# A change to a kernel

A Trainium2 kernel in Tile. Each change is traced through the code before it is run; then its result is given, and at the end why.

## The inputs

From the reference program:

~~~python
kernel_name = 'mk_prb_d2_jaxref_r4_7aa8d6'
~~~

The reference program's inputs, by name, type and shape:

~~~text
L0_attn_x: float32 [2, 2048, 256]
L0_attn_w_qkv: float32 [256, 768]
L0_attn_w_out: float32 [256, 256]
L0_ffn_w1: float32 [1024, 256]
L0_ffn_b1: float32 [1024]
L0_ffn_w2: float32 [256, 1024]
L0_ffn_b2: float32 [256]
L1_attn_time_mix_k: float32 [256]
L1_attn_time_mix_v: float32 [256]
L1_attn_time_mix_r: float32 [256]
L1_attn_W_k: float32 [256, 256]
L1_attn_W_v: float32 [256, 256]
L1_attn_W_r: float32 [256, 256]
L1_attn_W_o: float32 [256, 256]
L1_attn_time_decay: float32 [256]
L1_attn_time_first: float32 [256]
L1_ffn_router: float32 [256, 8]
L1_ffn_experts_gate: float32 [8, 256, 128]
L1_ffn_experts_up: float32 [8, 256, 128]
L1_ffn_experts_down: float32 [8, 128, 256]
L1_ffn_shared_gate: float32 [256, 256]
L1_ffn_shared_up: float32 [256, 256]
L1_ffn_shared_down: float32 [256, 256]
~~~

## The kernel

This version passes the check below. Parts that the changes do not touch are left out, as marked.

~~~python
from collections import deque
from contextlib import ExitStack
import numpy as np
import concourse.bass as bass
import concourse.tile as tile
from concourse import bass_isa, mybir
from concourse._compat import with_exitstack
from concourse.masks import make_identity
F32 = mybir.dt.float32
F32R = mybir.dt.float32r
F16 = mybir.dt.float16
I32 = mybir.dt.int32
U32 = mybir.dt.uint32
AF = mybir.ActivationFunctionType
ALU = mybir.AluOpType
AX = mybir.AxisListType
PSUM = bass.MemoryType.PSUM
DRAM = bass.MemoryType.DRAM
B, T, C = 2, 2048, 256
NH, HD = 16, 16
HID = 1024
NE = 8
ED = 128
P = 128
CH = 512
NT = CH // P
NCHUNK = B * T // CH
CT = 256
N2 = CT // P
CPB = T // CH
VW = NH * 17 + 15
EPS = 1e-5
NEG = -3.0e38
BOUND = 31.0
LAG = 2
PACE = 560.0
GROUPS = [(0, 4), (4, 7), (7, 8)]
PEQ = mybir.EngineType.PE
SPQ = mybir.EngineType.SP
INPUTS = [
# ... lines 41 to 46 left out
class Layer:
    def __init__(self, tc, io, out, ctx):
        self.tc, self.nc, self.io, self.out, self.ctx = tc, tc.nc, io, out, ctx
        self.V, self.S, self.G, self.PE = tc.nc.vector, tc.nc.scalar, tc.nc.gpsimd, tc.nc.tensor
        pool = lambda n, b, **k: ctx.enter_context(tc.tile_pool(name=n, bufs=b, **k))
        self.cp = pool("const", 1)
        self.sm = pool("small", 2)
        self.psS = pool("psS", 2, space=PSUM)
        self.psPV = pool("psPV", 1, space=PSUM)
        self.psM = pool("psM", 3, space=PSUM)
        self.dr = pool("dr", 1, space=DRAM)
    def mtile(self, name, dt=F32):
        n = CH if dt == F32 else 2 * CH
        return self.psM.tile([P, n], dt, tag="m", name=name)
    def const(self, name, shape, dt=F32):
        return self.cp.tile(shape, dt, tag=name, name=name)
    def setup(self):
        V, G, c, dr = self.V, self.G, self.const, self.dr
        self.id32 = c("id32", [P, P])
# ... lines 66 to 69 left out
        G.iota(self.iota, pattern=[[1, NE]], base=0, channel_multiplier=0, allow_small_or_imprecise_dtypes=True)
        self.iot = c("iot", [P, 40])
        G.iota(self.iot, pattern=[[1, 40]], base=0, channel_multiplier=0, allow_small_or_imprecise_dtypes=True)
# ... lines 73 to 77 left out
        self.xd = [dr.tile([CH, 2 * C], F16, name=f"xd{k}") for k in range(NCHUNK)]
        self.rd = [dr.tile([CH, C], F32, name=f"rd{k}") for k in range(NCHUNK)]
        self.x1d = [dr.tile([CH, C], F32, name=f"x1d{k}") for k in range(NCHUNK)]
        self.x2d = [dr.tile([CH, C], F32, name=f"x2d{k}") for k in range(NCHUNK)]
        self.cap = [CH * (b - a) for a, b in GROUPS]
        self.ntl = [-(-((2 * n + NE * (P - 1)) // P) // 2) * 2 for n in self.cap]
        self.xsd = [dr.tile([NE * (n + P), 2 * C], F16, name=f"xsd{k}") for k, n in enumerate(self.cap)]
        self.yd = [dr.tile([n * P, C], F32, name=f"yd{k}") for k, n in enumerate(self.ntl)]
    def col(self):
        self.nsc += 1
        return self.sc[:, self.nsc - 1 : self.nsc]
    def amax(self, i, src):
        V = self.V
        t = self.sm.tile([P, 1], F32, tag="am1", name="am1")
        V.tensor_reduce(t, src, AX.XY if len(src.shape) == 3 else AX.X, ALU.max, apply_absolute_value=True)
        V.tensor_tensor(self.am[:, i : i + 1], self.am[:, i : i + 1], t, ALU.max)
    def allmax(self, a, b):
        self.G.partition_all_reduce(self.amr[:, a:b], self.am[:, a:b], P, bass_isa.ReduceOp.absmax)
    def pow2(self, src):
        V = self.V
        e, r = self.col(), self.col()
        V.tensor_scalar(e, src, 1e-30, None, ALU.max)
        V.tensor_single_scalar(e.bitcast(I32), e.bitcast(I32), 0x7F800000, ALU.bitwise_and)
        V.reciprocal(r, e)
        return e, r
    def mulc(self, k, *xs):
        o = self.col()
        if len(xs) == 1:
            self.V.tensor_scalar(o, xs[0], k, None, ALU.mult)
        else:
            self.V.tensor_scalar(o, xs[0], xs[1], k, ALU.mult, ALU.mult)
            for x in xs[2:]:
                self.V.tensor_tensor(o, o, x, ALU.mult)
        return o
    def split(self, hi, lo, src, s, eng=None):
        if eng is self.S:
            self.S.activation(hi, src, AF.Copy, scale=s)
        elif eng is self.G:
            self.G.tensor_scalar(hi, src, s, 1.0, ALU.mult, ALU.mult)
        else:
            self.V.tensor_scalar(hi, src, s, None, ALU.mult)
        self.V.scalar_tensor_tensor(lo, src, s, hi, ALU.mult, ALU.subtract)
    def weights_a(self, st, p0):
        nc, V, S, G, PE, io, c = self.nc, self.V, self.S, self.G, self.PE, self.io, self.const
        w1 = st.tile([P, 8, C], F32, name="w1")
        nc.sync.dma_start(w1, io["L0_ffn_w1"].rearrange("(u p) d -> p u d", p=P))
        w2 = st.tile([P, 2, HID], F32, name="w2")
# ... lines 125 to 127 left out
        self.b2 = p0.tile([P, C], F32, name="b2")
        nc.sync.dma_start(self.b2, io["L0_ffn_b2"].partition_broadcast(P))
        wq = st.tile([P, 2, 3 * C], F32, name="wq")
        nc.sync.dma_start(wq, io["L0_attn_w_qkv"].rearrange("(u p) d -> p u d", p=P))
        id16 = st.tile([P, P], F16, name="id16")
        V.tensor_copy(id16, self.id32)
        s1 = st.tile([P, 8, C], F16, name="s1")
        S.activation(s1, w1, AF.Sign)
        s2 = st.tile([P, 2, HID], F16, name="s2")
        S.activation(s2, w2, AF.Sign)
        self.s1T = p0.tile([P, 2, HID], F16, name="s1T")
        self.s2T = p0.tile([P, 8, C], F16, name="s2T")
        for cc in range(2):
# ... lines 141 to 145 left out
        V.tensor_reduce(self.al1, w1, AX.X, ALU.add, apply_absolute_value=True)
        V.tensor_scalar(self.al1, self.al1, 1.0 / C, None, ALU.mult)
        al2 = c("al2", [P, 2])
        V.tensor_reduce(al2, w2, AX.X, ALU.add, apply_absolute_value=True)
# ... lines 150 to 162 left out
        self.sh = self.mulc(2.0**14, rh)
        V.tensor_scalar(al2, al2, self.mulc(2.0**-14 / HID, eh), None, ALU.mult)
        al2d = self.dr.tile([2, P], F32, name="al2d")
        nc.sync.dma_start(al2d.rearrange("u p -> p u"), al2)
        self.al2b = p0.tile([P, C], F32, name="al2b")
        nc.sync.dma_start(self.al2b, al2d.rearrange("u p -> (u p)").partition_broadcast(P))
        self.e0, self.r0 = self.pow2(self.amr[:, 2:3])
# ... lines 170 to 175 left out
    def weights_b(self, st):
        nc, V, S, G, PE, io, c = self.nc, self.V, self.S, self.G, self.PE, self.io, self.const
        wo = st.tile([P, 2, C], F32, name="wo")
# ... lines 179 to 186 left out
        W = {}
        for n in "kvro":
            W[n] = st.tile([P, 2, C], F32, name=f"W{n}")
# ... lines 190 to 192 left out
        gu = st.tile([P, NE + 2, 2, 2 * ED], F32, name="gu")
# ... lines 194 to 200 left out
        dn = st.tile([P, NE + 2, C], F32, name="dn")
# ... lines 202 to 206 left out
        om = self.sm.tile([P, 6], F32, tag="om", name="om")
# ... lines 208 to 222 left out
        self.ou = self.mulc(2.0**-17, self.e0, e1)
# ... lines 224 to 233 left out
        self.gts = self.mulc(2.0**-12, e3)
        e4, r4 = self.pow2(m(8))
        ws4 = self.mulc(2.0**11, r4)
        self.fu = self.mulc(2.0**-8, e3, e3, e4)
# ... lines 238 to 255 left out
        self.gu = c("guw", [P, NE + 2, 2, 2, 2 * ED], F16)
        self.dn = c("dnw", [P, NE + 2, 2, C], F16)
# ... lines 258 to 261 left out
    def layernorm(self, x, xn, name):
        V, G, wk = self.V, self.G, self.sm
        n = x.shape[1]
        st = wk.tile([P, n, 6], F32, tag="lnst", name=f"st{name}")
        mv = wk.tile([P, n, 2], F32, tag="lnmv", name=f"mv{name}")
        rs = wk.tile([P, n], F32, tag="lnrs", name=f"rs{name}")
# ... lines 268 to 272 left out
        for t in range(n):
            V.tensor_scalar(xn[:, t], x[:, t], mv[:, t, 0:1], rs[:, t : t + 1], ALU.subtract, ALU.mult)
    def halves(self, xhl, xn):
        self.S.copy(xhl[:, :, 0:C], xn)
        self.V.tensor_tensor(xhl[:, :, C:], xn, xhl[:, :, 0:C], ALU.subtract)
    def mm3(self, out, lh, ll, rh, rl, start, stop, **k):
        n = len(lh)
        seq = [(lh[i], rh[i]) for i in range(n)] + [(ll[i], rh[i]) for i in range(n)] + [(lh[i], rl[i]) for i in range(n)]
        for i, (a, b) in enumerate(seq):
            self.PE.matmul(out, a, b, start=start and i == 0, stop=stop and i == len(seq) - 1, **k)
    def prepare(self, c, xp):
        nc, V, G = self.nc, self.V, self.G
        x = xp.tile([P, NT, C], F32, tag="x", name=f"x{c}", bufs=3)
        nc.sync.dma_start(x, self.io["L0_attn_x"].flatten_outer_dims()[c * CH : (c + 1) * CH].rearrange("(t p) d -> p t d", p=P))
        xn = xp.tile([P, NT, C], F32, tag="xn", name=f"xn{c}", bufs=1)
        self.layernorm(x, xn, f"a{c}")
        xhl = xp.tile([P, NT, 2 * C], F16, tag="xhl", name=f"xhl{c}")
        self.halves(xhl, xn)
        xT = xp.tile([P, 4, CH], F16, tag="xT", name=f"xT{c}")
# ... lines 292 to 296 left out
        self.s0[c] = (x, xT, xp.tile([P, 8, 2, CH], F16, tag="h", name=f"h{c}"))
    def ffn_in(self, c, u, xp):
        S, PE = self.S, self.PE
        _, xT, h = self.s0[c]
        if u % 2 == 0:
            self.psh = self.psS.tile([P, 2, CH], F32, tag="s", name=f"psh{c}_{u}")
        ps = self.psh[:, u % 2]
        for k in range(4):
            PE.matmul(ps, self.s1T[:, k % 2, u * P : (u + 1) * P], xT[:, k], start=k == 0, stop=k == 3)
        hf = xp.tile([P, CH], F32, tag="hf", name=f"hf{c}_{u}", bufs=3)
        S.activation(hf, ps, AF.Gelu, bias=self.b1[:, u : u + 1], scale=self.al1[:, u : u + 1])
        self.split(h[:, u, 0], h[:, u, 1], hf, self.sh, self.G)
    def ffn_out(self, c, t, xp):
        V, G, PE = self.V, self.G, self.PE
        x, _, h = self.s0[c]
        ps = self.mtile(f"psr{c}_{t}")[:, 0:C]
        for u in range(8):
            for hl in range(2):
                PE.matmul(ps, h[:, u, hl, t * P : (t + 1) * P], self.s2T[:, u], start=u == 0 and hl == 0, stop=u == 7 and hl == 1)
        r = xp.tile([P, C], F32, tag="r", name=f"r{c}_{t}")
        V.tensor_tensor(r, ps, self.al2b, ALU.mult)
        G.tensor_tensor(r, r, x[:, t], ALU.add)
        self.nc.sync.dma_start(self.rd[c][t * P : (t + 1) * P], r)
    def stageA(self, c):
        nc, V, S, G, PE, wk = self.nc, self.V, self.S, self.G, self.PE, self.wk
        i = c % CPB
        ex = self.exact
        SD = F32 if ex else F16
        npk = 1 if ex else 2
        kTs, vs = [], []
        qT = [wk.tile([P, npk, CH], SD, tag="qT", name=f"qT{c}_{g}", bufs=6) for g in range(4)]
        xTs = {}
        def load(t):
            xTs[t] = wk.tile([P, 4, P], F16, tag="xTa", name=f"xTa{c}_{t}", bufs=2)
            nc.sync.dma_start_transpose(xTs[t], self.xd[c][t * P : (t + 1) * P])
        load(0)
        yield 0
        for t in range(NT):
# ... lines 335 to 338 left out
            kT = self.kv.tile([P, 4 * npk, P], SD, tag="kT", name=f"kT{nm}")
            v = self.kv.tile([P, VW], F32, tag="v", name=f"v{nm}")
# ... lines 341 to 352 left out
            ra = wk.tile([P, CH], F32, tag="ra", name=f"ra{nm}", bufs=1)
            rb = wk.tile([P, CH], F32, tag="rb", name=f"rb{nm}", bufs=1)
# ... lines 355 to 359 left out
            rot = wk.tile([P, CH], F32, tag="rot", name=f"rot{nm}", bufs=2)
# ... lines 361 to 366 left out
            else:
                S.activation(ra, rot, AF.Square)
                n2 = self.sm.tile([P, 2 * NH], F32, tag="n2", name=f"n2{nm}")
                V.tensor_reduce(n2, ra.rearrange("p (h e) -> p h e", e=16), AX.X, ALU.add)
                kr = self.sm.tile([P, NH], F32, tag="kr", name=f"kr{nm}")
# ... lines 372 to 384 left out
                bd = self.sm.tile([P, NH], F32, tag="bd", name=f"bd{nm}")
# ... lines 386 to 393 left out
        self.kTs[c], self.vs[c], self.qTs[c] = kTs, vs, qT
    def exact_rows(self, c, t, rq, rk, qT, kT, kTs):
        V, S, PE, wk = self.V, self.S, self.PE, self.wk
        nm = f"{c}_{t}"
# ... lines 398 to 401 left out
        V.tensor_copy(ks[:, :, 0:16], rk)
        def turn(src, dsts, w):
            ps = self.mtile(f"psx{nm}_{w}")
            for g in range(4):
                PE.transpose(ps[:, g * P : (g + 1) * P], src[:, 4 * g : 4 * g + 4, :].rearrange("p a b -> p (a b)"), self.id32)
            for g, dst in enumerate(dsts):
                V.tensor_copy(dst, ps[:, g * P : (g + 1) * P])
# ... lines 409 to 411 left out
        tiles = [x for cc in range(c - c % CPB, c) for x in self.kTs[cc]] + kTs + [kT]
        m = self.sm.tile([P, NH, CPB + 1], F32, tag="xm", name=f"xm{nm}")
        V.memset(m, NEG)
        for h in range(NH):
# ... lines 416 to 425 left out
            ra = wk.tile([P, P], F32, tag="ra", name=f"xd{nm}_{h}", bufs=1)
# ... lines 427 to 429 left out
        V.tensor_scalar(qs[:, :, 16:17], qs[:, :, 16:17], -1.0, None, ALU.mult)
        turn(qs, q, 2)
    def scores(self, c, g, j, a):
        V, S, G, PE, wk = self.V, self.S, self.G, self.PE, self.wk
        i, c0 = c % CPB, c - c % CPB
        qT, kT = self.qTs[c], self.kTs[c0 + j // NT][j % NT]
        q0 = max(0, j - i * NT) * P
        pr = 2 * g + a
        s = self.psS.tile([P, 2, CH], F32, tag="s", name=f"s{c}_{g}_{j}_{a}")
        for b in range(2):
            r, n, m = (slice(64 * a + 32 * b, 64 * a + 32 * b + 32), g, 0) if self.exact else (slice(64 * b, 64 * b + 64), pr, a)
            PE.matmul(s[:, b, q0:], kT[r, n, :], qT[g][r, m, q0:], start=True, stop=True)
        if self.exact and j >= i * NT:
            sd = s[:, :, q0 : q0 + P]
            V.tensor_tensor(sd, sd, self.maskT.unsqueeze(1).to_broadcast([P, 2, P]), ALU.add)
        p = wk.tile([P, 2, CH], F32, tag="p", name=f"p{c}_{g}_{j}_{a}", bufs=3)
        S.activation(p[:, :, q0:], s[:, :, q0:], AF.Exp)
        if j >= i * NT:
            pd = p[:, :, q0 : q0 + P]
            G.affine_select(pd, pd, pattern=[[0, 2], [1, P]], compare_op=ALU.is_ge, fill=0.0, base=0, channel_multiplier=-1)
        return p
    def weigh(self, c, g, j, a, p):
        V, PE, wk = self.V, self.PE, self.wk
        i, c0 = c % CPB, c - c % CPB
        nk = (i + 1) * NT
        v = self.vs[c0 + j // NT][j % NT]
        q0 = max(0, j - i * NT) * P
        if j == 0 and a == 0:
            self.pv = self.psPV.tile([P, CH], F32, tag="pv", name=f"pv{c}_{g}")
            if g == 0:
                self.o = wk.tile([P, NT, C], F32, tag="o", name=f"o{c}", bufs=1)
        pv, o = self.pv, self.o
        for b in range(2):
            h, r = 4 * g + 2 * a + b, 64 * a + 32 * b
            PE.matmul(pv[r : r + 32, q0:], v[:, 17 * h : 17 * h + 32], p[:, b, q0:], start=j == 0, stop=j == nk - 1, skip_group_check=True)
        if j < nk - 1 or a == 0:
            return
        oT = wk.tile([P, CH], F32, tag="oT", name=f"oT{c}_{g}", bufs=1)
        V.tensor_copy(oT, pv)
        ps = self.mtile(f"pso{c}_{g}")
        for t in range(NT):
            PE.transpose(ps[:, t * P : (t + 1) * P], oT[:, t * P : (t + 1) * P], self.id32)
        p4 = ps.rearrange("p (t h e) -> p t h e", t=NT, e=32)
        rc = self.sm.tile([P, NT, 4], F32, tag="rc", name=f"rc{c}_{g}")
        V.tensor_scalar(rc, p4[:, :, :, 16], 1e-30, None, ALU.max)
        V.reciprocal(rc, rc)
        for t in range(NT):
            V.tensor_tensor(
                o[:, t, 64 * g : 64 * g + 64].rearrange("p (h e) -> p h e", e=16), p4[:, t, :, 0:16],
                rc[:, t].unsqueeze(2).to_broadcast([P, 4, 16]), ALU.mult,
            )
    def stageC(self, c, o):
        nc, V, S, PE, wk = self.nc, self.V, self.S, self.PE, self.wk
        for t in range(NT):
            r = wk.tile([P, C], F32, tag="r0", name=f"r0{c}_{t}", bufs=2)
            nc.sync.dma_start(r, self.rd[c][t * P : (t + 1) * P])
            oT = wk.tile([P, 2, 2 * P], F16, tag="oTs", name=f"oTs{c}_{t}", bufs=1)
            ps = self.mtile(f"psoc{c}_{t}")
            for cc in range(2):
                PE.transpose(ps[:, cc * P : (cc + 1) * P], o[:, t, cc * P : (cc + 1) * P], self.id32)
            self.split(oT[:, 0], oT[:, 1], ps[:, 0:C], self.so, S)
            yield 250
            ps = self.mtile(f"psx1{c}_{t}")[:, 0:C]
            f = lambda hl: [oT[:, hl, cc * P : (cc + 1) * P] for cc in range(2)]
            w = lambda hl: [self.wo[:, hl, cc] for cc in range(2)]
            self.mm3(ps, f(0), f(1), w(0), w(1), True, True)
            V.scalar_tensor_tensor(r, ps, self.ou, r, ALU.mult, ALU.add)
            nc.sync.dma_start(self.x1d[c][t * P : (t + 1) * P], r)
            yield 650
    def stageD(self, c, hf):
        nc, V, S, G, PE, wk = self.nc, self.V, self.S, self.G, self.PE, self.wk
        first = c % CPB == 0 and hf == 0
        nm = f"{c}_{hf}"
        grp = next(k for k, (a, b) in enumerate(GROUPS) if a <= c < b)
        cap, SR = self.cap[grp], self.cap[grp] + P
        n0 = (c - GROUPS[grp][0]) * NT + hf * N2
        t2 = lambda tag, shape=(P, 2, CT), dt=F32, bufs=1: wk.tile(list(shape), dt, tag=tag, name=f"{tag}{nm}", bufs=bufs)
        small = lambda n, sh, dt=F32: self.sm.tile(sh, dt, tag=n, name=f"{n}{nm}")
        rows = slice(hf * CT, (hf + 1) * CT)
        x1 = t2("x1", (P, N2, C))
        nc.sync.dma_start(x1, self.x1d[c][rows].rearrange("(t p) d -> p t d", p=P))
        if n0 == 0:
            V.memset(self.cnt, 0.0)
        if first:
            V.memset(self.carry, 0.0)
            V.memset(self.carry[:, 0, :], NEG)
        yield 0
        xn = t2("xn2", (P, N2, C))
        self.layernorm(x1, xn, f"b{nm}")
        xhl = t2("xhl2", (P, N2, 2 * C), F16)
        self.halves(xhl, xn)
        xT = t2("xT2", (P, 4, CT), F16)
# ... lines 522 to 535 left out
        mx, pb, sm = small("rmx", [P, N2]), small("rpb", [P, N2, NE]), small("rsm", [P, N2])
# ... lines 537 to 544 left out
        m8, i8 = small("rm8", [P, N2, 8]), small("ri8", [P, N2, 8], U32)
        for t in range(N2):
            V.max(m8[:, t], pb[:, t])
            V.max_index(i8[:, t], m8[:, t], pb[:, t])
        tl = slice(n0, n0 + N2)
        ei, cf, rk = self.ei[:, tl], self.cf[:, tl], self.rk[:, tl]
        V.tensor_copy(ei, i8[:, :, 0:2])
        V.tensor_scalar(ei, ei, 7.0, None, ALU.min)
        V.tensor_copy(cf, m8[:, :, 0:2])
        oh = small("roh", [P, N2 * 2, NE])
        ef = ei.rearrange("p t k -> p (t k)").unsqueeze(2).to_broadcast([P, N2 * 2, NE])
        V.tensor_tensor(oh, self.iota.unsqueeze(1).to_broadcast([P, N2 * 2, NE]), ef, ALU.is_equal)
        oa = small("roa", [P, N2, NE], F16)
        o4 = oh.rearrange("p (t k) e -> p t k e", k=2)
        V.tensor_tensor(oa, o4[:, :, 0], o4[:, :, 1], ALU.add)
        yield 0
        ps = self.mtile(f"psrk{nm}")
        for m, mat in enumerate((self.below, self.ones)):
            PE.matmul(ps[:, m * N2 * NE : (m + 1) * N2 * NE], mat, oa.rearrange("p t e -> p (t e)"), start=True, stop=True)
        rr = small("rrr", [P, N2, NE])
        for t in range(N2):
            V.tensor_tensor(rr[:, t], ps[:, t * NE : (t + 1) * NE], self.cnt, ALU.add)
            V.tensor_tensor(self.cnt, self.cnt, ps[:, (N2 + t) * NE : (N2 + t + 1) * NE], ALU.add)
        for t in range(N2):
            V.tensor_tensor(o4[:, t], o4[:, t], rr[:, t].unsqueeze(1).to_broadcast([P, 2, NE]), ALU.mult)
        V.tensor_reduce(rk.rearrange("p t k -> p (t k)"), oh, AX.X, ALU.add)
        V.tensor_scalar(rk, rk, float(cap - 1), None, ALU.min)
        po = small("rpo", [P, N2 * 2], I32)
        V.scalar_tensor_tensor(po, ei.rearrange("p t k -> p (t k)"), float(SR), rk.rearrange("p t k -> p (t k)"), ALU.mult, ALU.add)
        for t in range(N2):
            for k in range(2):
                G.indirect_dma_start(self.xsd[grp], bass.IndirectOffsetOnAxis(ap=po[:, 2 * t + k : 2 * t + k + 1], axis=0), xhl[:, t], None)
# ... lines 577 to 582 left out
        for m, (n, dst) in enumerate((("k", kS), ("v", vS), ("r", eR))):
            ms = wk.tile([P, 2, 2, CT], F16, tag="ms", name=f"ms{nm}{n}", bufs=2)
            mf = wk.tile([P, 2, CT], F32, tag="so", name=f"mf{nm}{n}", bufs=1)
# ... lines 586 to 606 left out
        po = Pt[:, :, 0:CT]
# ... lines 608 to 617 left out
        S.activation(sn, sn, AF.Exp, scale=-1.0)
# ... lines 619 to 625 left out
        S.activation(d1, d1, AF.Exp, scale=-1.0)
# ... lines 627 to 649 left out
        th = t2("kS")
        S.activation(f(th), pg[0], AF.Tanh, scale=self.gts)
# ... lines 652 to 654 left out
        hT = t2("ms", (P, 2, 2, CT), F16, 2)
# ... lines 656 to 658 left out
        for t in range(N2):
            tok = slice(t * P, (t + 1) * P)
            a = acc[:, t * C : (t + 1) * C]
            self.mm3(a, [hT[:, 0, u, tok] for u in range(2)], [hT[:, 1, u, tok] for u in range(2)], [self.dn[:, NE + u, 0] for u in range(2)], [self.dn[:, NE + u, 1] for u in range(2)], t == 0, False, skip_group_check=True)
            self.mm3(a, [yh[:, u, tok] for u in range(2)], [yl[:, u, tok] for u in range(2)], [self.wyo[:, 0, u] for u in range(2)], [self.wyo[:, 1, u] for u in range(2)], False, True, skip_group_check=True)
        V.scalar_tensor_tensor(f(xn), acc, self.fu, f(x1), ALU.mult, ALU.add)
        nc.sync.dma_start(self.x2d[c][rows].rearrange("(t p) d -> p t d", p=P), xn)
        yield 2600
    def stageE(self, grp):
        nc, V, S, G, PE, wk = self.nc, self.V, self.S, self.G, self.PE, self.wk
        cap, SR, ntl = self.cap[grp], self.cap[grp] + P, self.ntl[grp]
        nt = cap // P
        one = lambda n, sh, dt=F32: self.cp.tile(sh, dt, tag=n, name=f"{n}{grp}{self.exact}")
# ... lines 672 to 687 left out
        of, oi = one("eof", [P, 40]), one("eoi", [P, 40], I32)
# ... lines 689 to 700 left out
        _, at = nc.values_load_multi_w_load_instructions(ti[0:1, 0:NE], engines=[SPQ], min_val=0, max_val=NE * SR - P)
# ... lines 702 to 705 left out
        ei = self.ei[:, 0:nt].rearrange("p t k -> p (t k)")
# ... lines 707 to 711 left out
        cf = one(f"ecf{grp}", [P, nt * 2])
        V.tensor_copy(cf, self.cf[:, 0:nt].rearrange("p t k -> p (t k)"))
        yield 0
        xs = {}
        def load(i):
            if i % 8 == 0:
                n = min(8, ntl - i)
                _, self.off = nc.values_load_multi_w_load_instructions(oi[0:1, i : i + n], engines=[SPQ], min_val=0, max_val=NE * SR - P)
            xs[i] = wk.tile([P, 4, P], F16, tag="xe", name=f"xe{grp}_{i}", bufs=4)
            nc.sync.dma_start_transpose(xs[i], self.xsd[grp][bass.ds(self.off[i % 8], P), :])
# ... lines 722 to 724 left out
        hs = None
        for i in range(0, ntl + 2, 2):
            if i < ntl:
# ... lines 728 to 733 left out
                ps = self.mtile(f"pse{grp}_{i}")
                p4 = ps.rearrange("p (t k n) -> p t k n", t=2, k=2)
                ids = [self.eid[(i + t) % 8] for t in range(2)]
                for t in range(2):
                    x = xs.pop(i + t)
                    for k in range(2):
                        w = lambda hl: [self.gu[:, bass.ds(ids[t], 1), hl, cc, k * ED : (k + 1) * ED].rearrange("p a b -> p (a b)") for cc in range(2)]
                        self.mm3(p4[:, t, k], w(0), w(1), [x[:, cc] for cc in range(2)], [x[:, 2 + cc] for cc in range(2)], True, True)
                th = wk.tile([P, 2, P], F32, tag="eth", name=f"eth{grp}_{i}", bufs=2)
                S.activation(th, p4[:, :, 0], AF.Tanh, scale=self.gts)
                V.scalar_tensor_tensor(th, th, 1.0, p4[:, :, 0], ALU.add, ALU.mult)
                V.tensor_tensor(th, th, p4[:, :, 1], ALU.mult)
                hT = wk.tile([P, 2, 2 * P], F16, tag="ehT", name=f"ehT{grp}_{i}", bufs=2)
                self.split(hT[:, 0], hT[:, 1], th.rearrange("p a b -> p (a b)"), 2.0**-26, S)
                yield 1400
            if hs is not None:
                j, hp, idp = hs
                ps = self.mtile(f"psy{grp}_{j}")
                for t in range(2):
                    tok = slice(t * P, (t + 1) * P)
                    w = lambda hl: self.dn[:, bass.ds(idp[t], 1), hl].rearrange("p a b -> p (a b)")
                    self.mm3(ps[:, t * C : (t + 1) * C], [hp[:, 0, tok]], [hp[:, 1, tok]], [w(0)], [w(1)], True, True)
                ys = wk.tile([P, 2, C], F32, tag="ys", name=f"ys{grp}_{j}", bufs=2)
                S.activation(ys.rearrange("p a b -> p (a b)"), ps, AF.Copy, scale=self.fu)
                nc.sync.dma_start(self.yd[grp][j * P : (j + 2) * P].rearrange("(t p) d -> p t d", p=P), ys)
                yield 650
            hs = (i, hT, ids)
        for n in range(nt):
            c, r = GROUPS[grp][0] + n // NT, (n % NT) * P
            x2 = wk.tile([P, C], F32, tag="x2", name=f"x2{grp}_{n}", bufs=2)
            nc.sync.dma_start(x2, self.x2d[c][r : r + P])
            ys = []
            for k in range(2):
                y = wk.tile([P, C], F32, tag=f"yg{k}", name=f"yg{k}{grp}_{n}", bufs=1)
# ... lines 768 to 774 left out
    def run(self):
        tc, nc, V, G = self.tc, self.nc, self.V, self.G
        self.setup()
        self.s0 = {}
        with tc.tile_pool(name="p0", bufs=1) as p0, tc.tile_pool(name="xp", bufs=2) as xp:
            with tc.tile_pool(name="wsta", bufs=1) as st:
                self.weights_a(st, p0)
                self.prepare(0, xp)
            with tc.tile_pool(name="wstb", bufs=1) as st:
# ... lines 784 to 799 left out
        self.cnt = c("cnt", [P, NE])
# ... lines 801 to 804 left out
        self.ones = c("ones", [P, P], F16)
        V.memset(self.ones, 1.0)
        self.below = c("below", [P, P], F16)
        G.affine_select(self.below, self.ones, pattern=[[1, P]], compare_op=ALU.is_ge, fill=0.0, base=-1, channel_multiplier=-1)
        nt = max(self.cap) // P
        self.ei, self.cf, self.rk = c("ei", [P, nt, 2]), c("cf", [P, nt, 2]), c("rk", [P, nt, 2])
# ... lines 811 to 815 left out
        self.wk = self.ctx.enter_context(tc.tile_pool(name="work", bufs=1))
        self.kv = self.ctx.enter_context(tc.tile_pool(name="kv", bufs=T // P))
        self.body(False)
        bm = self.sm.tile([P, NH], F32, name="bm")
        G.partition_all_reduce(bm, self.bmax, P, bass_isa.ReduceOp.max)
        flag = self.sm.tile([P, 1], F32, name="flag")
        V.tensor_reduce(flag, bm, AX.X, ALU.max)
        V.tensor_single_scalar(flag, flag, 8 * BOUND, ALU.is_le)
        fi = self.sm.tile([P, 1], I32, name="fi")
# ... lines 825 to 837 left out
    def body(self, exact):
        self.exact = exact
        self.kTs, self.vs, self.qTs = {}, {}, {}
        for _ in self.stageA(0):
            pass
        rest, side = deque(), deque()
        nxt = None
        def step():
# ... lines 846 to 853 left out
            if r is None:
                q.popleft()
                return 0
            return r
        def weigh(c, g, j, a, p):
            self.weigh(c, g, j, a, p)
            if g == 3 and a == 1 and j == (c % CPB + 1) * NT - 1:
                rest.append(self.stageC(c, self.o))
                rest.extend(self.stageD(c, h) for h in range(2))
                for k, (_, b) in enumerate(GROUPS):
                    if b == c + 1:
                        rest.append(k)
        self.turn = 0
        late, credit = [], 0.0
        for c in range(NCHUNK):
            nk = (c % CPB + 1) * NT
            units = [(g, j, a) for g in range(4) for j in range(nk) for a in range(2)]
            last = (c + 1) % CPB == 0
            first = len(units) - 2 * nk + 12 if last else 2
            steps = 17 if exact else 18
            nxt = self.stageA(c + 1) if c + 1 < NCHUNK else None
            done = 0
            for n, (g, j, a) in enumerate(units):
                late.append((c, g, j, a, self.scores(c, g, j, a)))
                if len(late) > LAG:
                    weigh(*late.pop(0))
                if nxt is not None and n >= first:
# ... lines 881 to 899 left out
def emit(ctx: ExitStack, tc: tile.TileContext, io, out):
    Layer(tc, io, out, ctx).run()
def rope_tables():
    inv = (np.float32(1.0) / np.float32(10000.0) ** (np.arange(0, HD, 2, dtype=np.float32) / np.float32(HD))).astype(np.float32)
    f = np.outer(np.arange(T, dtype=np.float32), inv).astype(np.float32)
    cos, sin = np.cos(f), np.sin(f)
    t = np.zeros((2, T, HD), np.float32)
    t[0, :, 0::2] = cos
    t[0, :, 1::2] = cos
    t[1, :, 0::2] = -sin
    t[1, :, 1::2] = sin
    return t
def kernel(**inputs):
    import concourse.bacc as bacc
    from concourse.bass_utils import run_bass_kernel_spmd
    nc = bacc.Bacc("TRN2", target_bir_lowering=False, num_devices=1)
    arrays = {n: np.ascontiguousarray(inputs[n]) for n in INPUTS}
    arrays["tables"] = rope_tables()
    io = {n: nc.dram_tensor(f"in_{n}", a.shape, mybir.dt.from_np(a.dtype), kind="ExternalInput").ap() for n, a in arrays.items()}
    out = nc.dram_tensor("out", (B, T, C), F32, kind="ExternalOutput").ap()
    with tile.TileContext(nc) as tc:
        emit(tc, io, out)
    r = run_bass_kernel_spmd(nc, [{f"in_{n}": a for n, a in arrays.items()}], core_ids=[0])
    return r.results[0]["out"]
~~~

## The check

Each version is built for the chip and then run in the instruction-level simulator with its race detector on. The run must end, and the outputs must be finite and agree with the reference within bounds. A version can fail by a data race, a semaphore race, a deadlock, NaN or inf, wrong values, a read of memory that it has not written, or a refusal by the build. The simulator fills memory that was never written with NaN and refuses most reads of bytes that still belong to an earlier tile. Tile gives a tile its slot at its first write; tiles of one tag take their slots in the order in which the code first writes them, while other ready work may be reordered; a deadlock over slots is found when the kernel is built.

## Change 1, to the kernel above

~~~diff
--- before.py
+++ after.py
@@ -34,7 +34,8 @@
 BOUND = 31.0
 LAG = 2
 PACE = 560.0
-GROUPS = [(0, 4), (4, 7), (7, 8)]
+GROUPS = [(0, 4), (4, 7)]
+BLOCKS = [(c, 0, NT) for c in range(NCHUNK - 1)] + [(NCHUNK - 1, 0, N2), (NCHUNK - 1, N2, N2)]
 PEQ = mybir.EngineType.PE
 SPQ = mybir.EngineType.SP
 INPUTS = [
@@ -429,85 +430,94 @@
         V.tensor_reduce(qs[:, :, 16:17], m, AX.X, ALU.max)
         V.tensor_scalar(qs[:, :, 16:17], qs[:, :, 16:17], -1.0, None, ALU.mult)
         turn(qs, q, 2)
-    def scores(self, c, g, j, a):
+    def scores(self, blk, g, j, a):
         V, S, G, PE, wk = self.V, self.S, self.G, self.PE, self.wk
-        i, c0 = c % CPB, c - c % CPB
-        qT, kT = self.qTs[c], self.kTs[c0 + j // NT][j % NT]
-        q0 = max(0, j - i * NT) * P
-        pr = 2 * g + a
-        s = self.psS.tile([P, 2, CH], F32, tag="s", name=f"s{c}_{g}_{j}_{a}")
-        for b in range(2):
-            r, n, m = (slice(64 * a + 32 * b, 64 * a + 32 * b + 32), g, 0) if self.exact else (slice(64 * b, 64 * b + 64), pr, a)
-            PE.matmul(s[:, b, q0:], kT[r, n, :], qT[g][r, m, q0:], start=True, stop=True)
-        if self.exact and j >= i * NT:
+        c, t0, nq = blk
+        c0, f0 = c - c % CPB, (c % CPB) * NT + t0
+        kT = self.kTs[c0 + j // NT][j % NT]
+        q0, qw, nh = max(0, j - f0) * P, nq * P, 2 * NT // nq
+        s = self.psS.tile([P, nh, qw], F32, tag="s", name=f"s{c}_{t0}_{g}_{j}_{a}")
+        for b in range(nh):
+            h = nh * a + b
+            r, n, m = (slice(32 * h, 32 * h + 32), g, 0) if self.exact else (slice(64 * (h % 2), 64 * (h % 2) + 64), 2 * g + h // 2, h // 2)
+            PE.matmul(s[:, b, q0:], kT[r, n, :], self.qTs[c][g][r, m, t0 * P + q0 : t0 * P + qw], start=True, stop=True)
+        if self.exact and j >= f0:
             sd = s[:, :, q0 : q0 + P]
-            V.tensor_tensor(sd, sd, self.maskT.unsqueeze(1).to_broadcast([P, 2, P]), ALU.add)
-        p = wk.tile([P, 2, CH], F32, tag="p", name=f"p{c}_{g}_{j}_{a}", bufs=3)
+            V.tensor_tensor(sd, sd, self.maskT.unsqueeze(1).to_broadcast([P, nh, P]), ALU.add)
+        p = wk.tile([P, nh, qw], F32, tag="p", name=f"p{c}_{t0}_{g}_{j}_{a}", bufs=3)
         S.activation(p[:, :, q0:], s[:, :, q0:], AF.Exp)
-        if j >= i * NT:
+        if j >= f0:
             pd = p[:, :, q0 : q0 + P]
-            G.affine_select(pd, pd, pattern=[[0, 2], [1, P]], compare_op=ALU.is_ge, fill=0.0, base=0, channel_multiplier=-1)
+            G.affine_select(pd, pd, pattern=[[0, nh], [1, P]], compare_op=ALU.is_ge, fill=0.0, base=0, channel_multiplier=-1)
         return p
-    def weigh(self, c, g, j, a, p):
+    def weigh(self, blk, g, j, a, p):
         V, PE, wk = self.V, self.PE, self.wk
-        i, c0 = c % CPB, c - c % CPB
-        nk = (i + 1) * NT
+        c, t0, nq = blk
+        c0, f0 = c - c % CPB, (c % CPB) * NT + t0
+        nk, q0, qw, nh = f0 + nq, max(0, j - f0) * P, nq * P, 2 * NT // nq
         v = self.vs[c0 + j // NT][j % NT]
-        q0 = max(0, j - i * NT) * P
         if j == 0 and a == 0:
-            self.pv = self.psPV.tile([P, CH], F32, tag="pv", name=f"pv{c}_{g}")
+            self.pv = self.psPV.tile([P, CH], F32, tag="pv", name=f"pv{c}_{t0}_{g}")
             if g == 0:
-                self.o = wk.tile([P, NT, C], F32, tag="o", name=f"o{c}", bufs=1)
+                self.o = wk.tile([P, nq, C], F32, tag="o", name=f"o{c}_{t0}", bufs=1)
         pv, o = self.pv, self.o
-        for b in range(2):
-            h, r = 4 * g + 2 * a + b, 64 * a + 32 * b
-            PE.matmul(pv[r : r + 32, q0:], v[:, 17 * h : 17 * h + 32], p[:, b, q0:], start=j == 0, stop=j == nk - 1, skip_group_check=True)
-        if j < nk - 1 or a == 0:
+        for b in range(nh):
+            k = nh * a + b
+            h, r = 4 * g + k, 32 * k
+            PE.matmul(pv[r : r + 32, q0:qw], v[:, 17 * h : 17 * h + 32], p[:, b, q0:], start=j == 0, stop=j == nk - 1, skip_group_check=True)
+        if j < nk - 1 or nh * (a + 1) < 4:
             return
-        oT = wk.tile([P, CH], F32, tag="oT", name=f"oT{c}_{g}", bufs=1)
-        V.tensor_copy(oT, pv)
-        ps = self.mtile(f"pso{c}_{g}")
-        for t in range(NT):
+        oT = wk.tile([P, CH], F32, tag="oT", name=f"oT{c}_{t0}_{g}", bufs=1)
+        V.tensor_copy(oT[:, 0:qw], pv[:, 0:qw])
+        ps = self.mtile(f"pso{c}_{t0}_{g}")
+        for t in range(nq):
             PE.transpose(ps[:, t * P : (t + 1) * P], oT[:, t * P : (t + 1) * P], self.id32)
-        p4 = ps.rearrange("p (t h e) -> p t h e", t=NT, e=32)
-        rc = self.sm.tile([P, NT, 4], F32, tag="rc", name=f"rc{c}_{g}")
+        p4 = ps[:, 0:qw].rearrange("p (t h e) -> p t h e", t=nq, e=32)
+        rc = self.sm.tile([P, nq, 4], F32, tag="rc", name=f"rc{c}_{t0}_{g}")
         V.tensor_scalar(rc, p4[:, :, :, 16], 1e-30, None, ALU.max)
         V.reciprocal(rc, rc)
-        for t in range(NT):
+        for t in range(nq):
             V.tensor_tensor(
                 o[:, t, 64 * g : 64 * g + 64].rearrange("p (h e) -> p h e", e=16), p4[:, t, :, 0:16],
                 rc[:, t].unsqueeze(2).to_broadcast([P, 4, 16]), ALU.mult,
             )
-    def stageC(self, c, o):
+    def stageC(self, blk, o):
         nc, V, S, PE, wk = self.nc, self.V, self.S, self.PE, self.wk
-        for t in range(NT):
-            r = wk.tile([P, C], F32, tag="r0", name=f"r0{c}_{t}", bufs=2)
-            nc.sync.dma_start(r, self.rd[c][t * P : (t + 1) * P])
-            oT = wk.tile([P, 2, 2 * P], F16, tag="oTs", name=f"oTs{c}_{t}", bufs=1)
-            ps = self.mtile(f"psoc{c}_{t}")
+        c, t0, nq = blk
+        if nq < NT:
+            x1 = self.x1[c, t0 // N2] = wk.tile([P, N2, C], F32, tag="x1", name=f"x1{c}_{t0}", bufs=1)
+        for t in range(nq):
+            rows = slice((t0 + t) * P, (t0 + t + 1) * P)
+            r = wk.tile([P, C], F32, tag="r0", name=f"r0{c}_{t0}_{t}", bufs=2)
+            nc.sync.dma_start(r, self.rd[c][rows])
+            oT = wk.tile([P, 2, 2 * P], F16, tag="oTs", name=f"oTs{c}_{t0}_{t}", bufs=1)
+            ps = self.mtile(f"psoc{c}_{t0}_{t}")
             for cc in range(2):
                 PE.transpose(ps[:, cc * P : (cc + 1) * P], o[:, t, cc * P : (cc + 1) * P], self.id32)
             self.split(oT[:, 0], oT[:, 1], ps[:, 0:C], self.so, S)
             yield 250
-            ps = self.mtile(f"psx1{c}_{t}")[:, 0:C]
+            ps = self.mtile(f"psx1{c}_{t0}_{t}")[:, 0:C]
             f = lambda hl: [oT[:, hl, cc * P : (cc + 1) * P] for cc in range(2)]
             w = lambda hl: [self.wo[:, hl, cc] for cc in range(2)]
             self.mm3(ps, f(0), f(1), w(0), w(1), True, True)
-            V.scalar_tensor_tensor(r, ps, self.ou, r, ALU.mult, ALU.add)
-            nc.sync.dma_start(self.x1d[c][t * P : (t + 1) * P], r)
+            V.scalar_tensor_tensor(x1[:, t] if nq < NT else r, ps, self.ou, r, ALU.mult, ALU.add)
+            if nq == NT:
+                nc.sync.dma_start(self.x1d[c][rows], r)
             yield 650
     def stageD(self, c, hf):
         nc, V, S, G, PE, wk = self.nc, self.V, self.S, self.G, self.PE, self.wk
         first = c % CPB == 0 and hf == 0
         nm = f"{c}_{hf}"
-        grp = next(k for k, (a, b) in enumerate(GROUPS) if a <= c < b)
-        cap, SR = self.cap[grp], self.cap[grp] + P
-        n0 = (c - GROUPS[grp][0]) * NT + hf * N2
+        grp = next((k for k, (a, b) in enumerate(GROUPS) if a <= c < b), None)
+        n0 = 0 if grp is None else (c - GROUPS[grp][0]) * NT + hf * N2
         t2 = lambda tag, shape=(P, 2, CT), dt=F32, bufs=1: wk.tile(list(shape), dt, tag=tag, name=f"{tag}{nm}", bufs=bufs)
         small = lambda n, sh, dt=F32: self.sm.tile(sh, dt, tag=n, name=f"{n}{nm}")
         rows = slice(hf * CT, (hf + 1) * CT)
-        x1 = t2("x1", (P, N2, C))
-        nc.sync.dma_start(x1, self.x1d[c][rows].rearrange("(t p) d -> p t d", p=P))
+        if (c, hf) in self.x1:
+            x1 = self.x1[c, hf]
+        else:
+            x1 = t2("x1", (P, N2, C))
+            nc.sync.dma_start(x1, self.x1d[c][rows].rearrange("(t p) d -> p t d", p=P))
         if n0 == 0:
             V.memset(self.cnt, 0.0)
         if first:
@@ -547,7 +557,7 @@
             V.max(m8[:, t], pb[:, t])
             V.max_index(i8[:, t], m8[:, t], pb[:, t])
         tl = slice(n0, n0 + N2)
-        ei, cf, rk = self.ei[:, tl], self.cf[:, tl], self.rk[:, tl]
+        ei, cf = self.ei[:, tl], self.cf[:, tl]
         V.tensor_copy(ei, i8[:, :, 0:2])
         V.tensor_scalar(ei, ei, 7.0, None, ALU.min)
         V.tensor_copy(cf, m8[:, :, 0:2])
@@ -558,22 +568,26 @@
         o4 = oh.rearrange("p (t k) e -> p t k e", k=2)
         V.tensor_tensor(oa, o4[:, :, 0], o4[:, :, 1], ALU.add)
         yield 0
-        ps = self.mtile(f"psrk{nm}")
-        for m, mat in enumerate((self.below, self.ones)):
-            PE.matmul(ps[:, m * N2 * NE : (m + 1) * N2 * NE], mat, oa.rearrange("p t e -> p (t e)"), start=True, stop=True)
-        rr = small("rrr", [P, N2, NE])
-        for t in range(N2):
-            V.tensor_tensor(rr[:, t], ps[:, t * NE : (t + 1) * NE], self.cnt, ALU.add)
-            V.tensor_tensor(self.cnt, self.cnt, ps[:, (N2 + t) * NE : (N2 + t + 1) * NE], ALU.add)
-        for t in range(N2):
-            V.tensor_tensor(o4[:, t], o4[:, t], rr[:, t].unsqueeze(1).to_broadcast([P, 2, NE]), ALU.mult)
-        V.tensor_reduce(rk.rearrange("p t k -> p (t k)"), oh, AX.X, ALU.add)
-        V.tensor_scalar(rk, rk, float(cap - 1), None, ALU.min)
-        po = small("rpo", [P, N2 * 2], I32)
-        V.scalar_tensor_tensor(po, ei.rearrange("p t k -> p (t k)"), float(SR), rk.rearrange("p t k -> p (t k)"), ALU.mult, ALU.add)
-        for t in range(N2):
-            for k in range(2):
-                G.indirect_dma_start(self.xsd[grp], bass.IndirectOffsetOnAxis(ap=po[:, 2 * t + k : 2 * t + k + 1], axis=0), xhl[:, t], None)
+        if grp is None:
+            cw = small("rcw", [P, N2, NE])
+            for t in range(N2):
+                V.tensor_tensor(o4[:, t], o4[:, t], m8[:, t, 0:2].unsqueeze(2).to_broadcast([P, 2, NE]), ALU.mult)
+            V.tensor_tensor(cw, o4[:, :, 0], o4[:, :, 1], ALU.add)
+            xe = [xT[:, :, t * P : (t + 1) * P] for t in range(N2)]
+            xo = xn
+            for e in range(NE):
+                ids = [e, e]
+                th = self.expert_in(f"{nm}_{e}", xe, ids, [cw[:, t, e : e + 1] for t in range(N2)])
+                yield 1300
+                hT = self.expert_turn(f"{nm}_{e}", th)
+                yield 250
+                ps = self.expert_out(f"{nm}_{e}", hT, ids)
+                f = lambda x: x.rearrange("p a b -> p (a b)")
+                V.scalar_tensor_tensor(f(xo), ps, self.fu, f(x1 if e == 0 else xo), ALU.mult, ALU.add)
+                yield 650
+            x1 = xo
+        else:
+            self.dispatch(grp, nm, n0, oa, o4, xhl)
         yield 100
         prev = x32[:, :, 0:CT]
         df = t2("d1")
@@ -664,6 +678,63 @@
         V.scalar_tensor_tensor(f(xn), acc, self.fu, f(x1), ALU.mult, ALU.add)
         nc.sync.dma_start(self.x2d[c][rows].rearrange("(t p) d -> p t d", p=P), xn)
         yield 2600
+    def expert_in(self, nm, xs, ids, coef=None):
+        V, S, wk = self.V, self.S, self.wk
+        ps = self.mtile(f"pse{nm}")
+        p4 = ps.rearrange("p (t k n) -> p t k n", t=2, k=2)
+        for t in range(2):
+            w = lambda hl: [self.expert(self.gu, ids[t])[:, hl, cc] for cc in range(2)]
+            self.mm3(ps[:, t * C : (t + 1) * C], [xs[t][:, cc] for cc in range(2)], [xs[t][:, 2 + cc] for cc in range(2)], w(0), w(1), True, True)
+        th = wk.tile([P, 2, P], F32, tag="eth", name=f"eth{nm}", bufs=2)
+        S.activation(th, p4[:, :, 0], AF.Tanh, scale=self.gts)
+        V.scalar_tensor_tensor(th, th, 1.0, p4[:, :, 0], ALU.add, ALU.mult)
+        if coef is None:
+            V.tensor_tensor(th, th, p4[:, :, 1], ALU.mult)
+        else:
+            for t in range(2):
+                V.scalar_tensor_tensor(th[:, t], th[:, t], coef[t], p4[:, t, 1], ALU.mult, ALU.mult)
+        return th
+    def expert(self, w, i):
+        if isinstance(i, int):
+            return w[:, i]
+        x = w[:, bass.ds(i, 1)]
+        return x.rearrange("p e a b c -> p (e a) b c") if len(x.shape) == 5 else x.rearrange("p e a b -> p (e a) b")
+    def expert_turn(self, nm, th):
+        ps = self.mtile(f"pth{nm}")
+        for t in range(2):
+            self.PE.transpose(ps[:, t * P : (t + 1) * P], th[:, t], self.id32)
+        hT = self.wk.tile([P, 2, 2 * P], F16, tag="ehT", name=f"ehT{nm}", bufs=2)
+        self.split(hT[:, 0], hT[:, 1], ps[:, 0 : 2 * P], 2.0**-26, self.S)
+        return hT
+    def expert_out(self, nm, hT, ids):
+        ps = self.mtile(f"psy{nm}")
+        for t in range(2):
+            tok = slice(t * P, (t + 1) * P)
+            w = lambda hl: [self.expert(self.dn, ids[t])[:, hl]]
+            self.mm3(ps[:, t * C : (t + 1) * C], [hT[:, 0, tok]], [hT[:, 1, tok]], w(0), w(1), True, True)
+        return ps
+    def dispatch(self, grp, nm, n0, oa, o4, xhl):
+        V, G, PE = self.V, self.G, self.PE
+        cap, SR = self.cap[grp], self.cap[grp] + P
+        tl = slice(n0, n0 + N2)
+        ei, rk = self.ei[:, tl], self.rk[:, tl]
+        small = lambda n, sh, dt=F32: self.sm.tile(sh, dt, tag=n, name=f"{n}{nm}")
+        ps = self.mtile(f"psrk{nm}")
+        for m, mat in enumerate((self.below, self.ones)):
+            PE.matmul(ps[:, m * N2 * NE : (m + 1) * N2 * NE], mat, oa.rearrange("p t e -> p (t e)"), start=True, stop=True)
+        rr = small("rrr", [P, N2, NE])
+        for t in range(N2):
+            V.tensor_tensor(rr[:, t], ps[:, t * NE : (t + 1) * NE], self.cnt, ALU.add)
+            V.tensor_tensor(self.cnt, self.cnt, ps[:, (N2 + t) * NE : (N2 + t + 1) * NE], ALU.add)
+        for t in range(N2):
+            V.tensor_tensor(o4[:, t], o4[:, t], rr[:, t].unsqueeze(1).to_broadcast([P, 2, NE]), ALU.mult)
+        V.tensor_reduce(rk.rearrange("p t k -> p (t k)"), o4.rearrange("p t k e -> p (t k) e"), AX.X, ALU.add)
+        V.tensor_scalar(rk, rk, float(cap - 1), None, ALU.min)
+        po = small("rpo", [P, N2 * 2], I32)
+        V.scalar_tensor_tensor(po, ei.rearrange("p t k -> p (t k)"), float(SR), rk.rearrange("p t k -> p (t k)"), ALU.mult, ALU.add)
+        for t in range(N2):
+            for k in range(2):
+                G.indirect_dma_start(self.xsd[grp], bass.IndirectOffsetOnAxis(ap=po[:, 2 * t + k : 2 * t + k + 1], axis=0), xhl[:, t], None)
     def stageE(self, grp):
         nc, V, S, G, PE, wk = self.nc, self.V, self.S, self.G, self.PE, self.wk
         cap, SR, ntl = self.cap[grp], self.cap[grp] + P, self.ntl[grp]
@@ -731,33 +802,19 @@
                 for k in (i + 2, i + 3):
                     if k < ntl:
                         load(k)
-                ps = self.mtile(f"pse{grp}_{i}")
-                p4 = ps.rearrange("p (t k n) -> p t k n", t=2, k=2)
                 ids = [self.eid[(i + t) % 8] for t in range(2)]
-                for t in range(2):
-                    x = xs.pop(i + t)
-                    for k in range(2):
-                        w = lambda hl: [self.gu[:, bass.ds(ids[t], 1), hl, cc, k * ED : (k + 1) * ED].rearrange("p a b -> p (a b)") for cc in range(2)]
-                        self.mm3(p4[:, t, k], w(0), w(1), [x[:, cc] for cc in range(2)], [x[:, 2 + cc] for cc in range(2)], True, True)
-                th = wk.tile([P, 2, P], F32, tag="eth", name=f"eth{grp}_{i}", bufs=2)
-                S.activation(th, p4[:, :, 0], AF.Tanh, scale=self.gts)
-                V.scalar_tensor_tensor(th, th, 1.0, p4[:, :, 0], ALU.add, ALU.mult)
-                V.tensor_tensor(th, th, p4[:, :, 1], ALU.mult)
-                hT = wk.tile([P, 2, 2 * P], F16, tag="ehT", name=f"ehT{grp}_{i}", bufs=2)
-                self.split(hT[:, 0], hT[:, 1], th.rearrange("p a b -> p (a b)"), 2.0**-26, S)
+                th = self.expert_in(f"{grp}_{i}", [xs.pop(i), xs.pop(i + 1)], ids)
                 yield 1400
             if hs is not None:
-                j, hp, idp = hs
-                ps = self.mtile(f"psy{grp}_{j}")
-                for t in range(2):
-                    tok = slice(t * P, (t + 1) * P)
-                    w = lambda hl: self.dn[:, bass.ds(idp[t], 1), hl].rearrange("p a b -> p (a b)")
-                    self.mm3(ps[:, t * C : (t + 1) * C], [hp[:, 0, tok]], [hp[:, 1, tok]], [w(0)], [w(1)], True, True)
+                j, tp, idp = hs
+                hT = self.expert_turn(f"{grp}_{j}", tp)
+                yield 250
+                ps = self.expert_out(f"{grp}_{j}", hT, idp)
                 ys = wk.tile([P, 2, C], F32, tag="ys", name=f"ys{grp}_{j}", bufs=2)
                 S.activation(ys.rearrange("p a b -> p (a b)"), ps, AF.Copy, scale=self.fu)
                 nc.sync.dma_start(self.yd[grp][j * P : (j + 2) * P].rearrange("(t p) d -> p t d", p=P), ys)
                 yield 650
-            hs = (i, hT, ids)
+            hs = (i, th, ids)
         for n in range(nt):
             c, r = GROUPS[grp][0] + n // NT, (n % NT) * P
             x2 = wk.tile([P, C], F32, tag="x2", name=f"x2{grp}_{n}", bufs=2)
@@ -855,26 +912,28 @@
                 q.popleft()
                 return 0
             return r
-        def weigh(c, g, j, a, p):
-            self.weigh(c, g, j, a, p)
-            if g == 3 and a == 1 and j == (c % CPB + 1) * NT - 1:
-                rest.append(self.stageC(c, self.o))
-                rest.extend(self.stageD(c, h) for h in range(2))
+        def weigh(blk, g, j, a, p):
+            self.weigh(blk, g, j, a, p)
+            c, t0, nq = blk
+            if g == 3 and (a + 1) * (2 * NT // nq) == 4 and j == (c % CPB) * NT + t0 + nq - 1:
+                rest.append(self.stageC(blk, self.o))
+                rest.extend(self.stageD(c, h) for h in range(t0 // N2, (t0 + nq) // N2))
                 for k, (_, b) in enumerate(GROUPS):
                     if b == c + 1:
                         rest.append(k)
-        self.turn = 0
+        self.turn, self.x1 = 0, {}
         late, credit = [], 0.0
-        for c in range(NCHUNK):
-            nk = (c % CPB + 1) * NT
-            units = [(g, j, a) for g in range(4) for j in range(nk) for a in range(2)]
+        for blk in BLOCKS:
+            c, t0, nq = blk
+            nk = (c % CPB) * NT + t0 + nq
+            units = [(g, j, a) for g in range(4) for j in range(nk) for a in range(nq // 2)]
             last = (c + 1) % CPB == 0
             first = len(units) - 2 * nk + 12 if last else 2
-            steps = 17 if exact else 18
+            steps = 18
             nxt = self.stageA(c + 1) if c + 1 < NCHUNK else None
             done = 0
             for n, (g, j, a) in enumerate(units):
-                late.append((c, g, j, a, self.scores(c, g, j, a)))
+                late.append((blk, g, j, a, self.scores(blk, g, j, a)))
                 if len(late) > LAG:
                     weigh(*late.pop(0))
                 if nxt is not None and n >= first:
~~~

### Trace

1. The diff, hunk by hunk.
   - `GROUPS` loses `(7, 8)`. `BLOCKS` is new: chunks 0 to 6 whole, chunk 7 as `(7, 0, 2)` and `(7, 2, 2)`.
   - `scores`: the "s" tile (PSUM) becomes `[P, nh, qw]`, with rows, q columns and the "p" tile to match.
   - `weigh`: "pv", "o", "oT" and "rc" take nq and qw.
   - `stageC`: for half blocks it writes an SBUF tile "x1" and skips the `x1d` store.
   - `stageD`: `grp` may be None; x1 is taken from `self.x1`; a dense loop runs over eight experts (tags "rcw", "eth", "ehT", "m"); otherwise `dispatch` runs.
   - New helpers: `expert_in`, `expert`, `expert_turn`, `expert_out`, `dispatch`.
   - `stageE`: tokens become the stationary operand, "eth" is kept across an iteration, and a transpose is added.
   - `body`: loops over blocks, and `steps` is 18.

2. Block arithmetic.
   - For `(3, 0, 4)`: f0 = 12, nk = 16, qw = 512, nh = 2, a in 0..1, as before.
   - For `(7, 0, 2)`: f0 = 12, nk = 14, qw = 256, nh = 4, a = 0 only. Last trip j = 13 gives q0 = 128 and q columns 128:256.
   - For `(7, 2, 2)`: f0 = 14, nk = 16. j = 14 gives q0 = 0 and columns 256:512; j = 15 gives 384:512.
   - Causality holds. In the fp16 path, head h = 3 uses rows 64:128, n = 2g + 1, m = 1, equal to the old a = 1, b = 1.

3. `weigh` with nh = 4: r = 0, 32, 64, 96, each output in its own quadrant of the pv bank. The Trainium skill states that start bits are cleared per bank and quadrant, so the four interleaved groups do not clear each other. The exit test `nh * (a + 1) < 4` is 4 < 4, false, so the flush happens at j = nk - 1. `oT[:, 0:256]` is written and only t = 0, 1 are transposed; `p4` covers 256 columns. No unwritten bytes are read.

4. Do two score matmuls now share a bank? The tile is 4 x 256 x 4 = 4096 bytes. b = 0 covers bytes 0 to 1023 and b = 1 covers 1024 to 2047, both in the first bank. Before, b = 1 began at byte 2048, in another bank. Their operands sit at rows 0:64 and 64:128, two different row tiles. The Trainium skill's PSUM page says two TensorE writes from different row tiles into one bank and quadrant collide, and queue order does not prevent it. This is a real hardware hazard; whether the race detector models it cannot be read here.

5. "x1" has one buffer. `rest` receives stageC(7a), stageD(7,0), stageC(7b), stageD(7,1). `popleft` at exhaustion suggests first in, first out, so the second "x1" is written after stageD(7,0) is traced. `x1[:, t]` is filled for t = 0, 1 before stageD reads it. The "o" tile of 7b is first written after 16 units; whether stageC(7a) has been traced by then depends on left-out lines of step and body.

6. Dense experts. `cw[:, t, e]` is the sum of the two one-hot rows times the top-two weights, one value per token. `expert_in` puts tokens on partitions: stationary `[P, 128]`, moving `[P, 256]`, output columns t*256 to t*256+255. `p4[:, t, 0]` is then gate and `p4[:, t, 1]` up, both in one bank. `coef[t]` is `[P, 1]`, legal as a pointer scalar. The `scalar_tensor_tensor` has one PSUM tensor input. `expert_turn` transposes `[tok, ED]` to `[ED, tok]`, which is what `dn` as moving operand contracts over. For e = 0 the sum starts from x1, later from xo. The sum lives in `xn`, already read by `halves`; whether left-out lines read `xn` later cannot be seen.

7. "eth" has two buffers. stageE writes th_i, yields, and only then transposes th_{i-2}. If stageD(7, 0) writes its own "eth" at that yield, its slot waits for a transpose traced later. That transpose needs only an "m" slot, so it may be reordered ahead. If stageD also reaches `pth` first, the "m" order could close a cycle. The alternation rule is in left-out lines of step, so this stays possible and unproven.

8. `dispatch`: `o4` is a view of `oh`, rearranged to `(t k) e`, the same elements as before. `rk` and `ei` use the same tl. `expert` with a register gives `[P, 2, 2, 256]` for gu and `[P, 2, 256]` for dn, correctly indexed by hl and cc. It closes.

9. Who delivers chunk 7 to the output?
   - With `GROUPS = [(0, 4), (4, 7)]`, `next(..., None)` gives grp = None for c = 7.
   - stageD ends with `V.scalar_tensor_tensor(f(xn), acc, self.fu, f(x1), ...)` and `nc.sync.dma_start(self.x2d[c][rows]..., xn)`. These are unchanged, so the finished rows go to the DRAM tile `x2d[7]`.
   - The visible reader of `x2d` is stageE: `c, r = GROUPS[grp][0] + n // NT, (n % NT) * P`, then `dma_start(x2, self.x2d[c][r : r + P])`.

10. Trips of that last loop. For grp 0, cap = 2048, nt = 16, c = 0..3. For grp 1, cap = 1536, nt = 12, c = 4..6. Before, grp 2 had cap = 512, nt = 4, c = 7. No c = 7 trip remains.
    - In `weigh`, `if b == c + 1` would need b = 8, which no longer exists, so no stageE is appended after chunk 7.

11. Can another line write out rows 1536:2048 of batch 1? No printed line of stageD, body or the helpers names `self.out`. The final combine needs x2 and the gathered "yg" tiles, so the output store belongs after those loads in stageE, in left-out lines 768 to 774. Those lines are untouched by the diff and loop over groups only. A separate copy from `x2d` elsewhere would have missed the expert sum in the passing version. Hence 512 output rows are never stored.

12. What do those rows hold? Memory never written is filled with NaN, and nothing on the chip reads them, so no read refusal arises. The NaN shows when the output is tested for finiteness.

13. Weighing. The missing store for chunk 7 is certain on every schedule and in both the fast and exact bodies. The row-tile bank sharing of step 4 would surface earlier, as a data race, if the detector models it. The "eth" cycle of step 7 needs a particular interleaving. The forecast is non-finite output in the last 512 rows.

Verdict before the run: it produces NaN or inf (chance of passing: 6 in 100).

### Result

The version failed with a data race.

~~~text
PsumBankConflict: PSUM bank conflict (core 0): PE WRITE(s7_0_0_0_0_12435) and the earlier PE WRITE(s7_0_0_0_0_12435) both use PSUM bank 0, partitions 0-31, and nothing orders them: the earlier instruction is PE instruction #8438 and engine PE is only synchronized with PE instructions through #8432. PSUM collision: two Tensor Engine matmuls from different row tiles (stationary operands at SBUF partitions 0 and 64, tiling mode 64x128) write the same PSUM bank quadrant (partitions 0-127 and 0-127) without ordering. The PE array runs different row tiles of one tiling mode concurrently; on trn2 this is NRT error 1004 (PSUM_COLLISION) at 4 or more fp32 columns per matmul and silently wrong sums at 1-2 columns.
Prior Instruction I-12436 :  PE Matmult wait:S[Activation_49]>=879 out=[dt.float32@s7_0_0_0_0_12435_set:[[1024, 128], [1, 256]]] in=[dt.float16@qT7_0_10106_set:[[1024, 64], [1, 256]], dt.float16@kT4_0_6808_set:[[1024, 64], [1, 128]]] start_tensor_calc=True stop_tensor_calc=True tile_size=(64, 128) tile_position=(0, 0) ldweights=False 
Current Instruction I-12437 :  PE Matmult out=[dt.float32@s7_0_0_0_0_12435_set+256:[[1024, 128], [1, 256]]] in=[dt.float16@qT7_0_10106_set+65536:[[1024, 64], [1, 256]], dt.float16@kT4_0_6808_set+65536:[[1024, 64], [1, 128]]] start_tensor_calc=True stop_tensor_calc=True tile_size=(64, 128) tile_position=(64, 0) ldweights=False 
~~~

## Trying a fix

Step 4 found it: I-12436 (partition 0) and I-12437 (partition 64, offset 256) share bank 0 of `s7_0_0_0_0`. In the `s` tile here each bank is to get one row tile; the exact body has four, hence head pairs at `CH` spacing. Steps 9 to 11 also leave chunk 7 without an output store.

~~~diff
--- before.py
+++ after.py
@@ -431,4 +431,6 @@
         V.tensor_scalar(qs[:, :, 16:17], qs[:, :, 16:17], -1.0, None, ALU.mult)
         turn(qs, q, 2)
+    def heads(self, nq, a):
+        return (2 * a, 2 * a + 1) if self.exact or nq == NT else (0, 2, 1, 3)
     def scores(self, blk, g, j, a):
         V, S, G, PE, wk = self.V, self.S, self.G, self.PE, self.wk
@@ -436,15 +438,15 @@
         c0, f0 = c - c % CPB, (c % CPB) * NT + t0
         kT = self.kTs[c0 + j // NT][j % NT]
-        q0, qw, nh = max(0, j - f0) * P, nq * P, 2 * NT // nq
-        s = self.psS.tile([P, nh, qw], F32, tag="s", name=f"s{c}_{t0}_{g}_{j}_{a}")
-        for b in range(nh):
-            h = nh * a + b
+        hs = self.heads(nq, a)
+        q0, qw, nh = max(0, j - f0) * P, nq * P, len(hs)
+        s = self.psS.tile([P, nh, CH if self.exact else qw], F32, tag="s", name=f"s{c}_{t0}_{g}_{j}_{a}")
+        for b, h in enumerate(hs):
             r, n, m = (slice(32 * h, 32 * h + 32), g, 0) if self.exact else (slice(64 * (h % 2), 64 * (h % 2) + 64), 2 * g + h // 2, h // 2)
-            PE.matmul(s[:, b, q0:], kT[r, n, :], self.qTs[c][g][r, m, t0 * P + q0 : t0 * P + qw], start=True, stop=True)
+            PE.matmul(s[:, b, q0:qw], kT[r, n, :], self.qTs[c][g][r, m, t0 * P + q0 : t0 * P + qw], start=True, stop=True)
         if self.exact and j >= f0:
             sd = s[:, :, q0 : q0 + P]
             V.tensor_tensor(sd, sd, self.maskT.unsqueeze(1).to_broadcast([P, nh, P]), ALU.add)
         p = wk.tile([P, nh, qw], F32, tag="p", name=f"p{c}_{t0}_{g}_{j}_{a}", bufs=3)
-        S.activation(p[:, :, q0:], s[:, :, q0:], AF.Exp)
+        S.activation(p[:, :, q0:], s[:, :, q0:qw], AF.Exp)
         if j >= f0:
             pd = p[:, :, q0 : q0 + P]
@@ -455,5 +457,5 @@
         c, t0, nq = blk
         c0, f0 = c - c % CPB, (c % CPB) * NT + t0
-        nk, q0, qw, nh = f0 + nq, max(0, j - f0) * P, nq * P, 2 * NT // nq
+        nk, q0, qw, hs = f0 + nq, max(0, j - f0) * P, nq * P, self.heads(nq, a)
         v = self.vs[c0 + j // NT][j % NT]
         if j == 0 and a == 0:
@@ -462,9 +464,8 @@
                 self.o = wk.tile([P, nq, C], F32, tag="o", name=f"o{c}_{t0}", bufs=1)
         pv, o = self.pv, self.o
-        for b in range(nh):
-            k = nh * a + b
+        for b, k in enumerate(hs):
             h, r = 4 * g + k, 32 * k
             PE.matmul(pv[r : r + 32, q0:qw], v[:, 17 * h : 17 * h + 32], p[:, b, q0:], start=j == 0, stop=j == nk - 1, skip_group_check=True)
-        if j < nk - 1 or nh * (a + 1) < 4:
+        if j < nk - 1 or hs[-1] < 3:
             return
         oT = wk.tile([P, CH], F32, tag="oT", name=f"oT{c}_{t0}_{g}", bufs=1)
@@ -677,5 +678,6 @@
             self.mm3(a, [yh[:, u, tok] for u in range(2)], [yl[:, u, tok] for u in range(2)], [self.wyo[:, 0, u] for u in range(2)], [self.wyo[:, 1, u] for u in range(2)], False, True, skip_group_check=True)
         V.scalar_tensor_tensor(f(xn), acc, self.fu, f(x1), ALU.mult, ALU.add)
-        nc.sync.dma_start(self.x2d[c][rows].rearrange("(t p) d -> p t d", p=P), xn)
+        dst = self.out.flatten_outer_dims()[c * CH + hf * CT : c * CH + (hf + 1) * CT] if grp is None else self.x2d[c][rows]
+        nc.sync.dma_start(dst.rearrange("(t p) d -> p t d", p=P), xn)
         yield 2600
     def expert_in(self, nm, xs, ids, coef=None):
@@ -916,5 +918,5 @@
             self.weigh(blk, g, j, a, p)
             c, t0, nq = blk
-            if g == 3 and (a + 1) * (2 * NT // nq) == 4 and j == (c % CPB) * NT + t0 + nq - 1:
+            if g == 3 and self.heads(nq, a)[-1] == 3 and j == (c % CPB) * NT + t0 + nq - 1:
                 rest.append(self.stageC(blk, self.o))
                 rest.extend(self.stageD(c, h) for h in range(t0 // N2, (t0 + nq) // N2))
@@ -927,5 +929,5 @@
             c, t0, nq = blk
             nk = (c % CPB) * NT + t0 + nq
-            units = [(g, j, a) for g in range(4) for j in range(nk) for a in range(nq // 2)]
+            units = [(g, j, a) for g in range(4) for j in range(nk) for a in range(4 // len(self.heads(nq, 0)))]
             last = (c + 1) % CPB == 0
             first = len(units) - 2 * nk + 12 if last else 2
~~~

Heads 0 and 2 fill one bank from partition 0, heads 1 and 3 the other from partition 64, and `weigh` reads `p` in the same order. The exact body keeps one head per bank. Tiles do not grow. The store gives chunk 7 its output rows. Remaining risks are the "eth" order, the changed unit count in the exact body, and left-out lines that may use `xn` or scale the experts otherwise. Chance of passing: 68 in 100.

The patched version passed the check.

The run confirms that the whole patch removes the reported conflict and ends with finite output within the bounds; it was not run on a chip. The patch cures the fault. It gives up four-head units in the exact body for chunk 7, which takes head pairs there. The store to `self.out` for chunk 7 was not tested alone; that nothing is still to be added to those rows is borne out by the values, which agree within the bounds. The printed lines do not show whether the run entered the exact body, so the exact part of the patch may rest on the code alone.

## Why change 1 failed

The deciding rule is in the message and in the Trainium skill's PSUM page, which agree: different row tiles of one tiling mode must not write one bank and quadrant together without ordering, and disjoint columns do not help. In the passing kernel each `s[:, b]` held CH = 512 F32 columns, a whole bank, which kept the row tiles apart. At 128 or 256 columns a chip would raise error 1004.

The second fault, of steps 9 to 11, has a plain rule: rows computed into a DRAM tile reach the output only if some trip carries them there. No run showed its effect, since the race stopped the failing version first.

The trace in hindsight. Step 4 found the cause with the right bytes and rows, then closed with "whether the race detector models it cannot be read here". Step 13 turned that doubt into a lower rank, "if the detector models it". The check names a data race as a failure, and the skill's rule had already settled that the chip forbids these writes. The fault also comes early: it arises in the first scores of chunk 7, while finiteness is judged at the end.

Step 4 also left out the exact body, where the operands of b = 0 and b = 1 start at SBUF partitions 0 and 32, again two different row tiles, and both outputs lie in one bank.

Steps 9 to 12 named the second fault. The printed lines show that no trip of the last loop of stageE takes chunk 7; that no other line stores its rows rests on left-out lines. The slot cycle of step 7 was never shown, and the patched version built and passed with the order of "eth" unchanged.

To carry over. When a PSUM tile is reshaped so that several matmul outputs fit one 2 KiB bank, list for each bank and quadrant the SBUF start partitions of the operands. Different row tiles of one tiling mode there can collide when only PE queue order stands between the writes, and disjoint columns do not help.
